# A change to a kernel

A Trainium2 kernel in raw Bass. Each change is traced through the code before it is run; then its result is given, and at the end why.

## The inputs

From the reference program:

~~~python
kernel_name = 'mk_early_fusion_d1_tok_img768_r4_259458'
~~~

The reference program's inputs, by name, type and shape:

~~~text
x: float32 [8, 3, 224, 224]
txt: float32 [8, 128, 192]
L0_tok_w: float32 [192, 768]
L0_tok_b: float32 [192]
L0_tok_cls_token: float32 [1, 1, 192]
L0_tok_pos_embedding: float32 [1, 730, 192]
L0_attn_W1: float32 [192, 384]
L0_attn_b1: float32 [384]
L0_attn_W2: float32 [192, 384]
L0_attn_b2: float32 [384]
L0_attn_conv_w: float32 [384, 1, 4]
L0_attn_conv_b: float32 [384]
L0_attn_Wf: float32 [384, 192]
L0_attn_bf: float32 [192]
L0_attn_A: float32 [384, 16]
L0_attn_WB: float32 [384, 16]
L0_attn_bB: float32 [16]
L0_attn_WC: float32 [384, 16]
L0_attn_bC: float32 [16]
L0_attn_WD: float32 [384, 384]
L0_attn_bD: float32 [384]
L0_attn_Dvec: float32 [384]
L0_ffn_phi: float32 [192, 64, 1]
L0_ffn_scale: float32 [1]
L0_ffn_w1: float32 [64, 192, 768]
L0_ffn_b1: float32 [64, 768]
L0_ffn_w2: float32 [64, 768, 192]
L0_ffn_b2: float32 [64, 192]
~~~

## The kernel

This version passes the check below. Parts that the changes do not touch are left out, as marked.

~~~python
from contextlib import ExitStack
import concourse.bass as bass
from concourse import mybir
F32 = mybir.dt.float32
F32R = mybir.dt.float32r
ALU = mybir.AluOpType
ACT = mybir.ActivationFunctionType
AX = mybir.AxisListType
B = 8
P = 128
D = 192
HALF = D // 2
HID = 384
CT = HID // P
TAPS = 4
GRID = 27
NPATCH = GRID * GRID
NIMG = NPATCH + 1
NTXT = 128
SEQ = NIMG + NTXT
BLOCKS = (GRID + 1) * GRID
CH = 3
TILES = 7
TOK = TILES * P
LASTP = NPATCH - 5 * P
CLS = 5 * P + LASTP
TXT0 = 6 * P
SPLIT = 430
LSPLIT = TOK // 2
EXP = 64
FF = 768
KJ = FF // P
GROUP = 8
NG = EXP // GROUP
PAIRS = GROUP // 2
# ... lines 36 to 42 stand in the diff
SEG = ((0, NIMG), (TXT0, TOK))
def now(x):
    return x() if callable(x) else x
def build(nc, xp, txt, wt, tb, cls, pos, w1, w2, chan, wf, bf, phi, scale, ew1, eb1, ew2, eb2, out):
    with ExitStack() as ctx:
        def sb(name, shape, dt=F32):
            return ctx.enter_context(nc.sbuf_tensor(name, shape, dt))
        def sem(name):
            return ctx.enter_context(nc.semaphore(name))
        H = sb("H", [P, B, TILES, D])
# ... lines 53 to 55 left out
        ident = sb("ident", [P, P])
# ... lines 57 to 60 left out
        base = stage_lo_at + EARLY * UNIT * 4
        end = now(nc.sbuf_usable_end)
        def arena():
            at = [base]
            def take(name, shape, dt=F32):
                size = 4
                for n in shape[1:]:
                    size *= n
                t = nc.alloc_sbuf_tensor_at(name, shape, dt, offset=at[0])
# ... lines 70 to 104 stand in the diff
        sd1 = one("sd1", [P, TILES])
        rs1 = one("rs1", [P, TILES])
# ... lines 107 to 131 left out
        SEL = two("SEL", [P, 96])
        YS = two("YS", [P, PAIRS, 2 * D])
        YB = two("YB", [P, B, D])
        low_lo = nc.alloc_sbuf_tensor_at("low_lo", [P, EARLY, UNIT], F32R, offset=stage_lo_at)
        low_hi = nc.alloc_sbuf_tensor_at("low_hi", [P, SLOTS - EARLY, UNIT], F32R, offset=base)
        def stage(s):
            return stage_lo[:, s, :] if s < EARLY else stage_hi[:, s - EARLY, :]
        def low(s):
            return low_lo[:, s, :] if s < EARLY else low_hi[:, s - EARLY, :]
        PS = ctx.enter_context(nc.psum_tensor("PS", [P, 8, 512], F32))
        def bank(i):
            return PS[:, i, :]
        def slot(first, t):
            return PS[:, first + t // 2 % 2, (t % 2) * 256:(t % 2) * 256 + D]
# ... lines 146 to 160 stand in the diff
        xb_done = [sem("xb_done0"), sem("xb_done1")]
        xb_used = [sem("xb_used0"), sem("xb_used1")]
        le_ready, max_ready, exp_done, pad_done, rec_done, d_ready = (sem(n) for n in ("le_ready", "max_ready", "exp_done", "pad_done", "rec_done", "d_ready"))
# ... lines 164 to 180 stand in the diff
        def hold(eng, held):
            eng.sem_inc(held, 1)
        def load_w1(sp, s, e0):
            dst = stage(s).rearrange("p (k h) -> p k h", k=3)
            sp.dma_start(dst[:, 0:2, :], ew1[bass.ds(e0, 2), 0:P, :].rearrange("e d h -> d e h")).then_inc(staged[s], 16)
            sp.dma_start(dst[0:64, 2, :], ew1[bass.ds(e0, 1), P:D, :].rearrange("e d h -> (e d) h")).then_inc(staged[s], 16)
            sp.dma_start(dst[64:P, 2, :], ew1[bass.ds(e0 + 1, 1), P:D, :].rearrange("e d h -> (e d) h")).then_inc(staged[s], 16)
        def load_w2(sp, s, e0):
            dst = stage(s).rearrange("p (c e n) -> p c e n", c=3, e=2)
# ... lines 190 to 195 stand in the diff
                n_const = [0]
                def const(dst, src):
                    sp.dma_start(dst, src).then_inc(in_const, 16)
                    n_const[0] += 1
                def load_x(b):
# ... lines 201 to 208 stand in the diff
                sp.dma_start(TBb[:, :], tb.unsqueeze(0).broadcast_to([P, D])).then_inc(in_pos, 16)
                sp.dma_start(CB[0:LASTP, :], tb.unsqueeze(0).broadcast_to([LASTP, D])).then_inc(in_pos, 16)
                sp.dma_start(CB[LASTP:LASTP + 1, :], cls).then_inc(in_pos, 16)
                const(H[:, :, 6, :], txt.rearrange("b p d -> p b d"))
                const(W12[:, :, 0:HID], w1.rearrange("(s q) h -> q s h", s=2))
                const(W12[:, :, HID:2 * HID], w2.rearrange("(s q) h -> q s h", s=2))
                const(CHAN[:, :, :], chan)
                const(Wf[:, :, :], wf.rearrange("(c p) d -> p c d", p=P))
                const(BF[:, :], bf.unsqueeze(0).broadcast_to([P, D]))
                const(PHI[:, :, :], phi.rearrange("(s q) n o -> q s (n o)", s=2))
                const(SC[:, :], scale.unsqueeze(0).broadcast_to([HALF, 1]))
                const(b1T[:, :, :], eb1)
                const(b2e[:, :], eb2)
# ... lines 222 to 232 stand in the diff
                nc.gpsimd.memset(ident[:, :], 0.0).then_inc(id_ready, 1)
                nc.gpsimd.memset(A[:, :, 0:TAPS - 1], 0.0).then_inc(a_pad, 1)
                nc.gpsimd.memset(AG[:, :, CLS + 1:TXT0], 0.0).then_inc(a_pad, 1)
                pool.wait_ge(id_ready, 1)
                nc.gpsimd.affine_select(out=ident[:, :], in_=ident[:, :], compare_op=ALU.not_equal, fill=1.0,
                                        base=0, pattern=[[-1, P]], channel_multiplier=1).then_inc(id_ready, 1)
                nc.gpsimd.memset(ones[:, :], 1.0).then_inc(id_ready, 1)
                pool.wait_ge(in_const, N_CONST)
# ... lines 241 to 268 left out
            def _(pe):
                def embed(b):
                    pe.wait_ge(in_x, b * 16 + 16)
                    for t in range(6):
                        m = P if t < 5 else LASTP
                        if t % 2 == 0:
                            wait(pe, emb_used, b * 3 + t // 4)
                        for c in range(CH):
                            for r in range(2):
                                at = r * GRID + t * P
                                mm = nc.tensor.matmul(slot(E_BANK, t)[0:m], X[:, c, at:at + m], Wt[:, c, r, :],
# ... lines 280 to 295 stand in the diff
                        c, half = i // 2, i % 2
# ... lines 297 to 304 stand in the diff
                    for t in range(TILES):
                        if t % 2 == 0:
                            wait(pe, wf_used, b * 4 + (t // 2 - 1))
                        for c in range(CT):
                            mm = nc.tensor.matmul(slot(F_BANK, t), AG[:, c, t * P:(t + 1) * P], Wf[:, c, :],
                                                  start=(c == 0), stop=(c == CT - 1))
# ... lines 311 to 348 stand in the diff
                def inputs_turn(s):
                    pe.wait_ge(xs_ready, s * 2)
                    pe.wait_ge(xb_used[0], uses_inputs(s))
                    hold(pe, held_pe)
# ... lines 353 to 368 stand in the diff
                        norm2_rows(b)
                    mixer_in(b, 2, 4)
                    if before:
                        logits(b)
                    mixer_in(b, 4, 6)
# ... lines 374 to 388 stand in the diff
                with pe.Fori(1, B - 1) as b:
                    step(b, True, True)
# ... lines 391 to 394 left out
                softmax_turns(B)
                inputs(B)
                inputs_turn(B)
            @block.scalar
            def _(act):
# ... lines 400 to 419 stand in the diff
                        wait(act, conv_done, b * CT)
                    for i in range(first, last):
                        c, half = i // 2, i % 2
                        lo, hi = (0, SPLIT) if half == 0 else (SPLIT, SEQ)
                        act.wait_ge(w_done, b * 12 + (i + 1))
                        nc.scalar.activation(A[:, c, TAPS - 1 + lo:TAPS - 1 + hi], bank(W_BANK + i % 2)[:, 0:hi - lo], ACT.Identity,
                                             bias=CHAN[:, c, TAPS + 1:TAPS + 2]).then_inc(a_ready, 1)
                        act.wait_ge(a_ready, b * 6 + (i + 1))
                        act.sem_inc(w_used, 1)
# ... lines 429 to 432 left out
                def keep_g(b):
                    for c in range(CT):
                        bias = CHAN[:, c, TAPS + 2:TAPS + 3]
                        act.wait_ge(w_done, b * 12 + (6 + 2 * c + 1))
                        src = bank(W_BANK)
                        nc.scalar.activation(AG[:, c, CLS:CLS + 1], src[:, 0:1], ACT.Silu, bias=bias)
                        nc.scalar.activation(AG[:, c, 0:SPLIT - 1], src[:, 1:SPLIT], ACT.Silu, bias=bias).then_inc(w_used, 1)
                        act.wait_ge(w_done, b * 12 + (6 + 2 * c + 2))
                        src = bank(W_BANK + 1)
                        nc.scalar.activation(AG[:, c, SPLIT - 1:NPATCH], src[:, 0:NIMG - SPLIT], ACT.Silu, bias=bias)
                        nc.scalar.activation(AG[:, c, TXT0:TOK], src[:, NIMG - SPLIT:SEQ - SPLIT], ACT.Silu, bias=bias).then_inc(w_used, 1)
                        act.wait_ge(w_used, b * 12 + (6 + 2 * c + 2))
                        act.sem_inc(g_ready, 1)
                def silu_conv(b):
                    for c in range(CT):
                        act.wait_ge(conv_done, b * CT + (c + 1))
# ... lines 449 to 459 stand in the diff
                    act.sem_inc(xb_used[0], 1)
                def root2_(b):
                    act.wait_ge(var2, b * 2 + 2)
# ... lines 463 to 478 stand in the diff
                def dispatch_exp(s):
                    act.wait_ge(max_ready, s * 4)
                    for i, (lo, hi) in enumerate(SEG):
                        nc.scalar.activation(LE[EXP:P, lo:hi], LE[EXP:P, lo:hi], ACT.Exp, bias=nmx[EXP:P, :],
                                             accum_out=es[EXP:P, i:i + 1]).then_inc(exp_done, 1)
# ... lines 484 to 490 stand in the diff
                    if before:
                        keep_x2t(b)
                    keep_a(b, 2, 4)
# ... lines 494 to 508 stand in the diff
                    if after:
                        keep_xnt(b + 1)
# ... lines 511 to 521 left out
            def _(dve):
                def row(b, t):
# ... lines 524 to 530 stand in the diff
                    for q in range(3):
                        wait(dve, emb_used, b * 3 + q)
                        dve.wait_ge(emb_done, b * 3 + (q + 1))
                        if q < 2:
                            nc.vector.tensor_tensor(rows(b, q), both(E_BANK, q), PB[:, 2 * q:2 * q + 2, :], ALU.add).then_inc(emb_used, 1)
                        else:
# ... lines 537 to 542 stand in the diff
                    dve.wait_ge(stats1, b * TILES + TILES)
                    hold(dve, held_dve)
                    for t in range(TILES):
                        nc.vector.bn_aggr(mv1[:, t, :], st1[:, t, :]).then_inc(mean1, 1)
                    dve.wait_ge(mean1, b * TILES + TILES)
# ... lines 548 to 556 stand in the diff
                        wait(dve, ag_ready, b * 9 + (3 * c - 6))
                        cv = CV[:, c, :]
                        nc.vector.tensor_scalar(cv, A[:, c, 0:SEQ], CHAN[:, c, 0:1], None, ALU.mult).then_inc(tap_done, 1)
                        for k in range(1, TAPS):
# ... lines 561 to 567 stand in the diff
                            nc.vector.bn_stats(st2[:, t, :], row(b, t)).then_inc(stats2, 1)
                    for q in range(4):
                        wait(dve, wf_used, b * 4 + q)
                        dve.wait_ge(wf_done, b * 4 + (q + 1))
                        if q < 3:
                            nc.vector.tensor_tensor(rows(b, q), both(F_BANK, q), rows(b, q), ALU.add).then_inc(wf_used, 1)
                        else:
                            nc.vector.tensor_tensor(row(b, 6), slot(F_BANK, 6), row(b, 6), ALU.add).then_inc(wf_used, 1)
                        if q > 0:
                            stats(2 * q - 2, 2 * q - 1)
                    dve.wait_ge(wf_used, b * 4 + 4)
                    hold(dve, held_dve)
                    stats(6)
                    dve.wait_ge(stats2, b * TILES + TILES)
                    hold(dve, held_dve)
                    for t in range(TILES):
                        nc.vector.bn_aggr(mv2[:, t, :], st2[:, t, :]).then_inc(mean2, 1)
# ... lines 585 to 590 stand in the diff
                    nc.vector.tensor_tensor(nr2[:, :], sd2[:, 1, :], rs2[:, :], ALU.mult).then_inc(len2, 1)
                    dve.wait_ge(len2, b * 5 + 2)
                    nc.vector.tensor_scalar(nq2[:, :], nr2[:, :], EPS_L2, None, ALU.max).then_inc(len2, 1)
                    dve.wait_ge(len2, b * 5 + 3)
                    nc.vector.reciprocal(ri2[:, :], nq2[:, :]).then_inc(len2, 1)
# ... lines 596 to 602 stand in the diff
                def dispatch_max(s):
                    dve.wait_ge(le_ready, s * 2)
                    for i, (lo, hi) in enumerate(SEG):
                        nc.vector.reduce_max(mx2[EXP:P, i:i + 1], LE[EXP:P, lo:hi], AX.X).then_inc(max_ready, 1)
# ... lines 607 to 609 left out
                    nc.vector.tensor_scalar(nmx[EXP:P, :], mxa[EXP:P, :], -1.0, None, ALU.mult).then_inc(max_ready, 1)
                def dispatch_scale(s):
# ... lines 612 to 615 left out
                    dve.wait_ge(rec_done, s * 2)
# ... lines 617 to 623 stand in the diff
                    nc.vector.tensor_tensor(CS[:, :, :], src, rmx[:, :].unsqueeze(2).broadcast_to([P, TILES, EXP]), ALU.subtract).then_inc(cs_ready, 1)
                    dve.wait_ge(cs_ready, s * 1)
                    dve.sem_inc(xb_used[0], 1)
                def combine_sum(s):
                    dve.wait_ge(ce_ready, s * 1)
                    nc.vector.reduce_sum(rsm[:, :], CE[:, :, 0:EXP], AX.X).then_inc(rsum_done, 1)
# ... lines 630 to 636 stand in the diff
                def keep_xt(s):
                    dve.wait_ge(xb_done[0], uses_inputs(s) + 1)
                    nc.vector.tensor_copy(XT[:, :, bass.ds(s - 1, 1), :].rearrange("p h o n -> p h (o n)"),
                                          bank(X_BANK)[:, 0:2 * EXP].rearrange("p (h n) -> p h n", h=2)).then_inc(xb_used[0], 1)
                dve.wait_ge(in_pos, 6 * 16)
                nc.vector.tensor_tensor(PB[:, 0:5, :], PB[:, 0:5, :], TBb[:, :].unsqueeze(1).broadcast_to([P, 5, D]), ALU.add).then_inc(pos_ready, 1)
                nc.vector.tensor_tensor(PB[0:LASTP + 1, 5, :], PB[0:LASTP + 1, 5, :], CB[0:LASTP + 1, :], ALU.add).then_inc(pos_ready, 1)
                dve.wait_ge(in_const, N_CONST)
                nc.vector.tensor_tensor(PSQ[:, :, :], PHI[:, :, :], PHI[:, :, :], ALU.mult).then_inc(phi_sq, 1)
                dve.wait_ge(phi_root, 1)
                nc.vector.tensor_scalar(pr[:, :], pn[:, :], EPS_L2, None, ALU.max).then_inc(phi_clip, 1)
                dve.wait_ge(phi_clip, 1)
                nc.vector.reciprocal(pn[:, :], pr[:, :]).then_inc(phi_rec, 1)
                dve.wait_ge(phi_rec, 1)
                nc.vector.tensor_scalar(pr[:, :], pn[:, :], SC[:, 0:1], None, ALU.mult).then_inc(phi_sc, 1)
                dve.wait_ge(phi_sc, 1)
                for s in range(2):
                    nc.vector.tensor_tensor(PHN[:, s, :].rearrange("p (r n) -> p r n", r=2), PHI[:, s, :].unsqueeze(1).broadcast_to([HALF, 2, EXP]),
# ... lines 655 to 674 stand in the diff
                with dve.Fori(1, B - 1) as b:
# ... lines 676 to 701 left out
        with nc.Block() as block:
            @block.sync
            def _(sp):
                def load(g, p, second):
                    k = unit_w2(g, p) if second else unit_w1(g, p)
                    wait(sp, w_spent, k * 3 - 21)
                    if second:
# ... lines 709 to 717 stand in the diff
                    for p in range(PAIRS):
                        load(g, p, False)
                        load(g, p, True)
                for p in range(PAIRS):
                    load(NG, p, True)
            @block.gpsimd
            def _(pool):
# ... lines 725 to 732 left out
                def send(g):
                    for p in range(PAIRS):
                        pool.wait_ge(ys_ready, g * PAIRS + (p + 1))
                        for k in range(2):
                            e = 2 * p + k
                            for r in range(2):
                                n = g * GROUP + e + EXP * r
                                dst = YB[n:n + 1, :, :]
# ... lines 741 to 746 left out
            def _(pe):
                def first(g, p):
# ... lines 749 to 752 left out
                    for c in range(3):
# ... lines 754 to 756 left out
                        for n in range(2):
                            cols = slice(n * HID, (n + 1) * HID)
                            for i, w in enumerate((WH[:, ring, cols], low(s)[:, c * CHUNK + n * HID:c * CHUNK + (n + 1) * HID])):
                                mm = nc.tensor.matmul(bank(H_BANK + n)[:, 0:HID], x, w,
                                                      start=(p == 0 and c == 0 and i == 0), stop=(p == PAIRS - 1 and c == 2 and i == 1))
                        mm.then_inc(w_spent, 1)
                def turn(g):
# ... lines 764 to 766 left out
                    for j in range(KJ):
                        at = (j % 3) * 96
                        mm = nc.tensor.matmul(bank(T_BANK + j // 3)[:, at:at + 96], hs[:, :, j], SEL[:, :], start=True, stop=True)
                        if j % 3 == 2:
                            mm.then_inc(t_done, 1)
                def second(g, p):
# ... lines 773 to 777 left out
                    for c in range(3):
                        pe.wait_ge(lo_done, k * 3 + (c + 1))
                        ring = (3 * s + c) % HIS
                        for j in range(2):
                            x = HH[:, 2 * c + j, :, :, :].rearrange("p e r b -> p (e r b)")
                            for i, w in enumerate((WH[:, ring, :], low(s)[:, c * CHUNK:(c + 1) * CHUNK])):
                                w = w.rearrange("p (e j d) -> p e j d", e=2, j=2)[:, :, j, :]
                                mm = nc.tensor.matmul(bank(Y_BANK + p % 2)[:, 0:2 * D], x, w,
# ... lines 786 to 841 left out
            def _(dve):
                def diagonal(g):
# ... lines 844 to 846 left out
                    for part in range(2):
                        for n, (r, s, k, at) in enumerate(((slice(0, P), 0, 0, 0), (slice(0, P), 0, 1, P + 16), (slice(0, 64), 1, 0, 2 * P), (slice(64, P), 1, 1, 2 * P + 16))):
                            src = x[r, s, :, :].rearrange("p b (q k) -> p q b k", k=2)[:, :, :, k]
# ... lines 850 to 959 left out
~~~

## The check

Each version is built for the chip and then run in the instruction-level simulator with its race detector on. The run must end, and the outputs must be finite and agree with the reference within bounds. A version can fail by a data race, a semaphore race, a deadlock, NaN or inf, wrong values, a read of memory that it has not written, or a refusal by the build. The simulator fills memory that was never written with NaN and refuses most reads of bytes that still belong to an earlier tile.

## Change 1, to the kernel above

~~~diff
--- before.py
+++ after.py
@@ -36,7 +36,10 @@
 UNIT = 3 * FF
 CHUNK = UNIT // 3
 SLOTS = 8
-EARLY = 3
+EARLY = 1
+SLOT_AFTER_EMBED = 2
+SLOT_AFTER_MIXER = 4
+SLOT_AFTER_CONV = 5
 HIS = 6
 EPS_LN = 1e-5
 EPS_L2 = 1e-12
@@ -70,35 +73,45 @@
                 at[0] += (size + 31) // 32 * 32
                 assert at[0] <= end, (name, at[0], end)
                 return t
+            take.at = at
             return take
         one = arena()
         X = one("X", [P, CH, BLOCKS])
         Wt = one("Wt", [P, CH, 2, D])
         PB = one("PB", [P, 6, D])
+        PHI = one("PHI", [HALF, 2, EXP])
+        assert one.at[0] >= base + SLOT_AFTER_EMBED * UNIT * 4
+        XNH = one("XNH", [HALF, 2, SEQ], F32R)
+        XNL = one("XNL", [HALF, 2, SEQ], F32R)
+        WLa = one.at[0]
         W12 = one("W12", [HALF, 2, 2 * HID])
+        W12L = nc.alloc_sbuf_tensor_at("W12L", [HALF, 2, 2 * HID], F32R, offset=WLa)
+        W12H = one("W12H", [HALF, 2, 2 * HID], F32R)
+        assert one.at[0] >= base + SLOT_AFTER_MIXER * UNIT * 4
+        A = one("A", [P, CT, TAPS - 1 + SEQ])
+        assert one.at[0] >= base + SLOT_AFTER_CONV * UNIT * 4
+        CV = one("CV", [P, CT, SEQ])
+        assert one.at[0] >= base + (SLOTS - EARLY) * UNIT * 4
         CHAN = one("CHAN", [P, CT, TAPS + 3])
         Wf = one("Wf", [P, CT, D])
         BF = one("BF", [P, D])
-        PHI = one("PHI", [HALF, 2, EXP])
         PHN = one("PHN", [HALF, 2, 2 * EXP])
         SC = one("SC", [HALF, 1])
         pn = one("pn", [HALF, EXP])
         pr = one("pr", [HALF, EXP])
         XN = one("XN", [P, TILES, D])
         XN2 = one("XN2", [P, TILES, D])
-        XNT = one("XNT", [HALF, 2, SEQ])
+        X2T = one("X2T", [HALF, 2, TOK])
         CB, TBb = XN[:, 0, :], XN[:, 1, :]
-        ones = XNT[:, 0, 0:HALF]
-        X2T = one("X2T", [HALF, 2, TOK])
+        ones = CV[0:HALF, 0, 0:HALF]
         PSQ = X2T[:, :, 0:EXP]
-        A = one("A", [P, CT, TAPS - 1 + SEQ])
-        CV = one("CV", [P, CT, SEQ])
         AG = one("AG", [P, CT, TOK])
         LE = one("LE", [P, TOK])
         DT = one("DT", [P, TILES, EXP])
         CS = one("CS", [P, TILES, EXP])
         CE = one("CE", [P, TILES, 2 * EXP])
         XS = one("XS", [EXP, 4 * EXP])
+        nm1 = one("nm1", [P, TILES])
         st1 = one("st1", [P, TILES, 6])
         mv1 = one("mv1", [P, TILES, 2])
         ve1 = one("ve1", [P, TILES])
@@ -146,15 +159,17 @@
         def both(first, q):
             return PS[:, first + q % 2, :].rearrange("p (t n) -> p t n", t=2)[:, :, 0:D]
         W_BANK, E_BANK, F_BANK, X_BANK = 0, 2, 4, 6
+        TURN1 = (E_BANK, E_BANK + 1, X_BANK, X_BANK + 1)
+        TURN2 = (F_BANK, F_BANK + 1, X_BANK, X_BANK + 1)
         H_BANK, T_BANK, Y_BANK, O_BANK = 0, 2, 4, 6
         in_const, in_pos, in_cls = sem("in_const"), sem("in_pos"), sem("in_cls")
-        in_x = sem("in_x")
+        in_x, in_wt, w12_hi, w12_lo = sem("in_x"), sem("in_wt"), sem("w12_hi"), sem("w12_lo")
         pos_ready, cls_ready, zeroed, id_ready, a_pad = (sem(n) for n in ("pos_ready", "cls_ready", "zeroed", "id_ready", "a_pad"))
         phi_sq, phi_sum, phi_root, phi_clip, phi_rec, phi_sc, phi_ready = (sem("phi" + n) for n in "abcdefg")
         emb_done, emb_used = sem("emb_done"), sem("emb_used")
         stats1, mean1, var1, root1, rstd1, norm1 = (sem(n) for n in ("stats1", "mean1", "var1", "root1", "rstd1", "norm1"))
         stats2, mean2, var2, root2, len2, norm2 = (sem(n) for n in ("stats2", "mean2", "var2", "root2", "len2", "norm2"))
-        xnt_ready, x2t_ready = sem("xnt_ready"), sem("x2t_ready")
+        turned, xnt_high, xnt_ready, x2t_ready = sem("turned"), sem("xnt_high"), sem("xnt_ready"), sem("x2t_ready")
         w_done, w_used, a_ready, g_ready = sem("w_done"), sem("w_used"), sem("a_ready"), sem("g_ready")
         tap_done, conv_done, silu_done, ag_ready = sem("tap_done"), sem("conv_done"), sem("silu_done"), sem("ag_ready")
         bf_added, wf_done, wf_used = sem("bf_added"), sem("wf_done"), sem("wf_used")
@@ -164,17 +179,21 @@
         rmax_done, dt_ready, cs_ready, ce_ready, rsum_done, xs_ready = (sem(n) for n in ("rmax_done", "dt_ready", "cs_ready", "ce_ready", "rsum_done", "xs_ready"))
         staged = [sem(f"staged{s}") for s in range(SLOTS)]
         held_pe, held_dve, held_pool = sem("held_pe"), sem("held_dve"), sem("held_pool")
-        PER_STEP = (9, 7)
+        PER_STEP = (7, 5)
         def uses(s, j):
             if isinstance(s, int) and s == B:
-                return 4 + PER_STEP[j] * (B - 1) - 2
-            return s * PER_STEP[j] + (4 - PER_STEP[j])
+                return 2 + PER_STEP[j] * (B - 1) - 1
+            return s * PER_STEP[j] + (2 - PER_STEP[j])
         def uses_norm1(b, j):
             if isinstance(b, int) and b < 2:
-                return 2 * b
-            return uses(b - 1, j) + (6 - j)
+                return b
+            return uses(b - 1, j) + (5 if j == 0 else 4)
+        def turns(b, norm):
+            if norm == 1:
+                return 2 * b if isinstance(b, int) and b < 2 else b * 4 - 2
+            return b * 4 + (4 if not isinstance(b, int) or b < B - 1 else 2)
         def uses_inputs(s):
-            return uses(s, 0) + (8 if not isinstance(s, int) or s < B - 1 else 6)
+            return uses(s, 0) + (6 if not isinstance(s, int) or s < B - 1 else 5)
         def wait(eng, s, n):
             if not isinstance(n, int) or n > 0:
                 eng.wait_ge(s, n)
@@ -190,6 +209,17 @@
             src = ew2[bass.ds(e0, 2), :, :].rearrange("e (p c j) d -> p c e (j d)", c=3, j=2)
             for c in range(3):
                 sp.dma_start(dst[:, c, :, :], src[:, c, :, :]).then_inc(staged[s], 16)
+        def turned_columns(q):
+            if q < 2:
+                return ((slice(1 + q * 256, 257 + q * 256), slice(0, 256)),)
+            if q == 2:
+                return ((slice(513, NIMG), slice(0, P + LASTP)), (slice(0, 1), slice(P + LASTP, P + LASTP + 1)))
+            return ((slice(NIMG, SEQ), slice(0, P)),)
+        def load_unit(sp, k):
+            if k < PAIRS or k % 2 == 0:
+                load_w1(sp, k, 2 * k if k < PAIRS else GROUP + k - PAIRS)
+            else:
+                load_w2(sp, k, k - PAIRS - 1)
         with nc.Block() as block:
             @block.sync
             def _(sp):
@@ -201,8 +231,8 @@
                     if not (isinstance(b, int) and b == 0):
                         sp.wait_ge(emb_done, b * 3)
                     sp.dma_start(X[:, :, :], xp[bass.ds(b, 1), :, :, :].rearrange("o p c n -> (o p) c n")).then_inc(in_x, 16)
+                sp.dma_start(Wt[:, :, :, :], wt).then_inc(in_wt, 16)
                 load_x(0)
-                const(Wt[:, :, :, :], wt)
                 sp.dma_start(PB[:, 0:5, :], pos[1:1 + 5 * P, :].rearrange("(t p) d -> p t d", p=P)).then_inc(in_pos, 16)
                 sp.dma_start(PB[0:LASTP, 5, :], pos[1 + 5 * P:NIMG, :]).then_inc(in_pos, 16)
                 sp.dma_start(PB[LASTP:LASTP + 1, 5, :], pos[0:1, :]).then_inc(in_pos, 16)
@@ -222,11 +252,23 @@
                 sp.wait_ge(pos_ready, 2)
                 sp.wait_ge(zeroed, 1)
                 sp.dma_start(H[LASTP:LASTP + 1, :, 5, :], PB[LASTP:LASTP + 1, 5, :].unsqueeze(1).broadcast_to([1, B, D])).then_inc(in_cls, 16)
-                for p in range(EARLY):
-                    load_w1(sp, p, 2 * p)
+                for k in range(EARLY):
+                    load_unit(sp, k)
                 with sp.Fori(1, B) as b:
                     load_x(b)
-            N_CONST = 11 * 16
+                sp.wait_ge(emb_used, B * 3)
+                for k in range(EARLY, EARLY + SLOT_AFTER_EMBED):
+                    load_unit(sp, k)
+                sp.wait_ge(w_done, B * 12)
+                for k in range(EARLY + SLOT_AFTER_EMBED, EARLY + SLOT_AFTER_MIXER):
+                    load_unit(sp, k)
+                sp.wait_ge(conv_done, B * CT)
+                for k in range(EARLY + SLOT_AFTER_MIXER, EARLY + SLOT_AFTER_CONV):
+                    load_unit(sp, k)
+                sp.wait_ge(ag_ready, B * CT * 3)
+                for k in range(EARLY + SLOT_AFTER_CONV, SLOTS):
+                    load_unit(sp, k)
+            N_CONST = 10 * 16
             @block.gpsimd
             def _(pool):
                 nc.gpsimd.memset(H[:, :, 5, :], 0.0).then_inc(zeroed, 1)
@@ -280,16 +322,16 @@
                                                       start=(c + r == 0), stop=(c == CH - 1 and r == 1))
                         if t % 2:
                             mm.then_inc(emb_done, 1)
-                def transposes(src, normed, count, n0):
+                def transposes(src, normed, count, banks, n0):
                     for q in range(4):
-                        j = q % 2
-                        wait(pe, xb_used[j], n0[j] + q // 2)
+                        if q >= 2:
+                            wait(pe, xb_used[q - 2], n0[q - 2])
                         for t in range(2 * q, min(2 * q + 2, TILES)):
                             pe.wait_ge(normed, count + t + 1)
                             for s in range(2):
                                 at = s * 256 + (t % 2) * P
-                                mm = nc.tensor.transpose(bank(X_BANK + j)[0:HALF, at:at + P], src[:, t, s * HALF:(s + 1) * HALF], ident[:, :])
-                        mm.then_inc(xb_done[j], 1)
+                                mm = nc.tensor.transpose(bank(banks[q])[0:HALF, at:at + P], src[:, t, s * HALF:(s + 1) * HALF], ident[:, :])
+                        mm.then_inc(turned if q < 2 else xb_done[q - 2], 1)
                 def mixer_in(b, first, last):
                     pe.wait_ge(xnt_ready, b * 5 + 5)
                     for i in range(first, last):
@@ -297,8 +339,9 @@
                         lo, hi = (0, SPLIT) if half == 0 else (SPLIT, SEQ)
                         wait(pe, w_used, b * 12 + (i - 1))
                         for s in range(2):
-                            mm = nc.tensor.matmul(bank(W_BANK + i % 2)[:, 0:hi - lo], W12[:, s, c * P:(c + 1) * P], XNT[:, s, lo:hi],
-                                                  start=(s == 0), stop=(s == 1))
+                            for k, (w, x) in enumerate(((W12H, XNH), (W12H, XNL), (W12L, XNH))):
+                                mm = nc.tensor.matmul(bank(W_BANK + i % 2)[:, 0:hi - lo], w[:, s, c * P:(c + 1) * P], x[:, s, lo:hi],
+                                                      start=(s + k == 0), stop=(s == 1 and k == 2))
                         mm.then_inc(w_done, 1)
                 def mixer_out(b):
                     pe.wait_ge(ag_ready, b * 9 + 9)
@@ -311,38 +354,38 @@
                         if t % 2 or t == TILES - 1:
                             mm.then_inc(wf_done, 1)
                 def norm2_rows(s):
-                    transposes(XN2, norm2, s * TILES - TILES, (uses(s, 0), uses(s, 1)))
+                    transposes(XN2, norm2, s * TILES - TILES, TURN2, (uses(s, 0), uses(s, 1)))
                 def logits(s):
                     pe.wait_ge(x2t_ready, s * 4)
                     for j in range(2):
-                        pe.wait_ge(xb_used[j], uses(s, j) + 2)
+                        pe.wait_ge(xb_used[j], uses(s, j) + 1)
                         for h in range(2):
                             mm = nc.tensor.matmul(bank(X_BANK + j)[:, 0:LSPLIT], PHN[:, h, :], X2T[:, h, j * LSPLIT:(j + 1) * LSPLIT],
                                                   start=(h == 0), stop=(h == 1))
                         mm.then_inc(xb_done[j], 1)
                 def logit_rows(s):
                     pe.wait_ge(le_ready, s * 2)
-                    pe.wait_ge(xb_used[0], uses(s, 0) + 3)
+                    pe.wait_ge(xb_used[0], uses(s, 0) + 2)
                     hold(pe, held_pe)
                     for t in range(TILES):
                         mm = nc.tensor.transpose(bank(X_BANK)[:, t * EXP:(t + 1) * EXP], LE[0:EXP, t * P:(t + 1) * P], ident[0:EXP, 0:EXP])
                     mm.then_inc(xb_done[0], 1)
                 def softmax_turns(s):
                     pe.wait_ge(d_ready, s * 1)
-                    pe.wait_ge(xb_used[1], uses(s, 1) + 3)
+                    pe.wait_ge(xb_used[1], uses(s, 1) + 2)
                     hold(pe, held_pe)
                     for t in range(TILES):
                         mm = nc.tensor.transpose(bank(X_BANK + 1)[:, t * EXP:(t + 1) * EXP], LE[EXP:P, t * P:(t + 1) * P], ident[EXP:P, EXP:P])
                     mm.then_inc(xb_done[1], 1)
                     pe.wait_ge(ce_ready, s * 1)
                     for j, tiles in ((0, range(0, 4)), (1, range(4, TILES))):
-                        pe.wait_ge(xb_used[j], uses(s, j) + 4)
+                        pe.wait_ge(xb_used[j], uses(s, j) + 3)
                         for t in tiles:
                             mm = nc.tensor.transpose(bank(X_BANK + j)[:, (t % 4) * P:(t % 4 + 1) * P], CE[:, t, :], ident[:, :])
                         mm.then_inc(xb_done[j], 1)
                 def inputs(s):
                     pe.wait_ge(dt_ready, s * 1)
-                    pe.wait_ge(xb_used[0], uses(s, 0) + 5)
+                    pe.wait_ge(xb_used[0], uses(s, 0) + 4)
                     for t in range(TILES):
                         mm = nc.tensor.matmul(bank(X_BANK)[0:EXP, 0:D], DT[:, t, :], XN2[:, t, :], start=(t == 0), stop=(t == TILES - 1))
                     mm.then_inc(xb_done[0], 1)
@@ -353,16 +396,18 @@
                     for h in range(2):
                         mm = nc.tensor.transpose(bank(X_BANK)[:, h * EXP:(h + 1) * EXP], XS[:, h * P:(h + 1) * P], ident[0:EXP, 0:EXP])
                     mm.then_inc(xb_done[0], 1)
+                pe.wait_ge(in_wt, 16)
+                embed(0)
                 pe.wait_ge(in_const, N_CONST)
                 pe.wait_ge(id_ready, 3)
                 pe.wait_ge(phi_sq, 1)
                 for s in range(2):
                     mm = nc.tensor.matmul(bank(W_BANK)[0:HALF, 0:EXP], ones[:, :], PSQ[:, s, :], start=(s == 0), stop=(s == 1))
                 mm.then_inc(phi_sum, 1)
-                embed(0)
-                transposes(XN, norm1, 0, (0, 0))
+                transposes(XN, norm1, 0, TURN1, (0, 0))
                 pe.wait_ge(phi_root, 1)
                 pe.wait_ge(phi_ready, 2)
+                pe.wait_ge(w12_lo, 1)
                 def step(b, before, after):
                     mixer_in(b, 0, 2)
                     if before:
@@ -374,15 +419,15 @@
                     if before:
                         logit_rows(b)
                     mixer_in(b, 6, 12)
-                    if before:
-                        softmax_turns(b)
                     if after:
                         embed(b + 1)
+                    if before:
+                        softmax_turns(b)
                     mixer_out(b)
                     if before:
                         inputs(b)
                     if after:
-                        transposes(XN, norm1, b * TILES + TILES, (uses_norm1(b + 1, 0), uses_norm1(b + 1, 1)))
+                        transposes(XN, norm1, b * TILES + TILES, TURN1, (uses_norm1(b + 1, 0), uses_norm1(b + 1, 1)))
                     if before:
                         inputs_turn(b)
                 step(0, False, True)
@@ -400,20 +445,20 @@
                 def root1_(b):
                     act.wait_ge(var1, b + 1)
                     nc.scalar.activation(sd1[:, :], ve1[:, :], ACT.Sqrt).then_inc(root1, 1)
+                def norm1_(b):
+                    act.wait_ge(rstd1, b * 2 + 2)
+                    for t in range(TILES):
+                        nc.scalar.activation(XN[:, t, :], H[:, bass.ds(b, 1), t, :].rearrange("p o d -> p (o d)"), ACT.Identity,
+                                             bias=nm1[:, t:t + 1], scale=rs1[:, t:t + 1]).then_inc(norm1, 1)
                 def keep_xnt(b):
                     for q in range(4):
-                        j = q % 2
-                        act.wait_ge(xb_done[j], uses_norm1(b, j) + (q // 2 + 1))
-                        src = bank(X_BANK + j)[0:HALF, :].rearrange("p (s n) -> p s n", s=2)
                         if q < 2:
-                            nc.scalar.activation(XNT[:, :, 1 + q * 256:1 + (q + 1) * 256], src, ACT.Identity).then_inc(xnt_ready, 1)
-                        elif q == 2:
-                            nc.scalar.activation(XNT[:, :, 513:NIMG], src[:, :, 0:P + LASTP], ACT.Identity).then_inc(xnt_ready, 1)
-                            nc.scalar.activation(XNT[:, :, 0:1], src[:, :, P + LASTP:P + LASTP + 1], ACT.Identity).then_inc(xnt_ready, 1)
+                            act.wait_ge(turned, turns(b, 1) + (q + 1))
                         else:
-                            nc.scalar.activation(XNT[:, :, NIMG:SEQ], src[:, :, 0:P], ACT.Identity).then_inc(xnt_ready, 1)
-                        act.wait_ge(xnt_ready, b * 5 + (q + 1 if q < 2 else q + 2))
-                        act.sem_inc(xb_used[j], 1)
+                            act.wait_ge(xb_done[q - 2], uses_norm1(b, q - 2) + 1)
+                        for dst, src in turned_columns(q):
+                            nc.scalar.activation(XNH[:, :, dst], bank(TURN1[q])[0:HALF, :].rearrange("p (s n) -> p s n", s=2)[:, :, src],
+                                                 ACT.Identity).then_inc(xnt_high, 1)
                 def keep_a(b, first, last):
                     if first == 0:
                         act.wait_ge(a_pad, 2)
@@ -449,11 +494,11 @@
                         nc.scalar.activation(CV[:, c, :], CV[:, c, :], ACT.Silu, bias=CHAN[:, c, TAPS:TAPS + 1]).then_inc(silu_done, 1)
                 def keep_combine(s):
                     for j, lo, hi in ((0, 0, 4 * P), (1, 4 * P, TOK)):
-                        act.wait_ge(xb_done[j], uses(s, j) + 5)
+                        act.wait_ge(xb_done[j], uses(s, j) + 4)
                         nc.scalar.activation(CTt[:, bass.ds(s - 1, 1), lo:hi].rearrange("p o n -> p (o n)"), bank(X_BANK + j)[:, 0:hi - lo],
                                              ACT.Identity).then_inc(xb_used[j], 1)
                 def keep_inputs(s):
-                    act.wait_ge(xb_done[0], uses(s, 0) + 6)
+                    act.wait_ge(xb_done[0], uses(s, 0) + 5)
                     nc.scalar.activation(XS[:, 0:D], bank(X_BANK)[0:EXP, 0:D], ACT.Identity).then_inc(xs_ready, 1)
                     nc.scalar.activation(XS[:, D:4 * EXP], bank(X_BANK)[0:EXP, P:D], ACT.Identity).then_inc(xs_ready, 1)
                     act.wait_ge(xs_ready, s * 2)
@@ -463,16 +508,19 @@
                     nc.scalar.activation(sd2[:, :, :], ve2[:, :, :], ACT.Sqrt).then_inc(root2, 1)
                 def keep_x2t(s):
                     for q in range(4):
-                        j = q % 2
                         cols = 256 if q < 3 else P
-                        act.wait_ge(xb_done[j], uses(s, j) + (q // 2 + 1))
-                        src = bank(X_BANK + j)[0:HALF, :].rearrange("p (s n) -> p s n", s=2)[:, :, 0:cols]
+                        if q < 2:
+                            act.wait_ge(turned, turns(s - 1, 2) + (q + 1))
+                        else:
+                            act.wait_ge(xb_done[q - 2], uses(s, q - 2) + 1)
+                        src = bank(TURN2[q])[0:HALF, :].rearrange("p (s n) -> p s n", s=2)[:, :, 0:cols]
                         nc.scalar.activation(X2T[:, :, q * 256:q * 256 + cols], src, ACT.Identity).then_inc(x2t_ready, 1)
-                        act.wait_ge(x2t_ready, s * 4 + (q - 3))
-                        act.sem_inc(xb_used[j], 1)
+                        if q >= 2:
+                            act.wait_ge(x2t_ready, s * 4 + (q - 3))
+                            act.sem_inc(xb_used[q - 2], 1)
                 def keep_logits(s):
                     for j in range(2):
-                        act.wait_ge(xb_done[j], uses(s, j) + 3)
+                        act.wait_ge(xb_done[j], uses(s, j) + 2)
                         nc.scalar.activation(LE[:, j * LSPLIT:(j + 1) * LSPLIT], bank(X_BANK + j)[:, 0:LSPLIT], ACT.Identity).then_inc(le_ready, 1)
                         act.wait_ge(le_ready, s * 2 + (j - 1))
                         act.sem_inc(xb_used[j], 1)
@@ -484,7 +532,9 @@
                 act.wait_ge(in_const, N_CONST)
                 act.wait_ge(phi_sum, 1)
                 nc.scalar.activation(pn[:, :], bank(W_BANK)[0:HALF, 0:EXP], ACT.Sqrt).then_inc(phi_root, 1)
+                nc.scalar.activation(W12H[:, :, :], W12[:, :, :], ACT.Identity).then_inc(w12_hi, 1)
                 root1_(0)
+                norm1_(0)
                 keep_xnt(0)
                 def step(b, before, after):
                     keep_a(b, 0, 2)
@@ -494,15 +544,17 @@
                     if before:
                         keep_logits(b)
                     keep_a(b, 4, 6)
+                    keep_g(b)
+                    silu_conv(b)
                     if before:
                         dispatch_exp(b)
                         combine_exp(b)
-                    keep_g(b)
-                    silu_conv(b)
+                    if after:
+                        root1_(b + 1)
                     if before:
                         keep_combine(b)
                     if after:
-                        root1_(b + 1)
+                        norm1_(b + 1)
                     root2_(b)
                     if before:
                         keep_inputs(b)
@@ -524,7 +576,7 @@
                     return H[:, bass.ds(b, 1), t, :].rearrange("p o d -> p (o d)")
                 def rows(b, q):
                     return H[:, bass.ds(b, 1), 2 * q:2 * q + 2, :].rearrange("p o t d -> p (o t) d")
-                def norm_in(b):
+                def norm_in(b, middle):
                     def stats(*tiles):
                         for t in tiles:
                             nc.vector.bn_stats(st1[:, t, :], row(b, t)).then_inc(stats1, 1)
@@ -537,6 +589,8 @@
                             nc.vector.tensor_tensor(row(b, 4), slot(E_BANK, 4), PB[:, 4, :], ALU.add)
                             nc.vector.tensor_tensor(row(b, 5)[0:LASTP], slot(E_BANK, 5)[0:LASTP], PB[0:LASTP, 5, :], ALU.add).then_inc(emb_used, 1)
                         stats(*((6,), (0, 1), (2, 3))[q])
+                        if q == 1 and middle:
+                            middle()
                     dve.wait_ge(emb_used, b * 3 + 3)
                     hold(dve, held_dve)
                     stats(4, 5)
@@ -548,9 +602,19 @@
                     nc.vector.tensor_scalar(ve1[:, :], mv1[:, :, 1], EPS_LN, None, ALU.add).then_inc(var1, 1)
                     dve.wait_ge(root1, b + 1)
                     nc.vector.reciprocal(rs1[:, :], sd1[:, :]).then_inc(rstd1, 1)
-                    dve.wait_ge(rstd1, b + 1)
-                    for t in range(TILES):
-                        nc.vector.tensor_scalar(XN[:, t, :], row(b, t), mv1[:, t, 0:1], rs1[:, t:t + 1], ALU.subtract, ALU.mult).then_inc(norm1, 1)
+                    dve.wait_ge(rstd1, b * 2 + 1)
+                    nc.vector.scalar_tensor_tensor(out=nm1[:, :], in0=mv1[:, :, 0], scalar=-1.0, in1=rs1[:, :], op0=ALU.mult, op1=ALU.mult).then_inc(rstd1, 1)
+                def keep_xnt(b):
+                    done = 0
+                    for q in range(4):
+                        for dst, src in turned_columns(q):
+                            done += 1
+                            dve.wait_ge(xnt_high, b * 5 + done)
+                            nc.vector.tensor_tensor(XNL[:, :, dst], bank(TURN1[q])[0:HALF, :].rearrange("p (s n) -> p s n", s=2)[:, :, src],
+                                                    XNH[:, :, dst].bitcast(F32), ALU.subtract).then_inc(xnt_ready, 1)
+                        if q >= 2:
+                            dve.wait_ge(xnt_ready, b * 5 + done)
+                            dve.sem_inc(xb_used[q - 2], 1)
                 def conv(b, channels):
                     for c in channels:
                         dve.wait_ge(a_ready, b * 6 + (2 * c + 2))
@@ -561,7 +625,7 @@
                             dve.wait_ge(tap_done, b * 9 + (3 * c + k))
                             mm = nc.vector.scalar_tensor_tensor(out=cv, in0=A[:, c, k:k + SEQ], scalar=CHAN[:, c, k:k + 1], in1=cv, op0=ALU.mult, op1=ALU.add)
                             mm.then_inc(tap_done if k < TAPS - 1 else conv_done, 1)
-                def norm_mid(b, before):
+                def norm_mid(b, before, after):
                     dve.wait_ge(bf_added, b + 1)
                     def stats(*tiles):
                         for t in tiles:
@@ -585,6 +649,8 @@
                     dve.wait_ge(mean2, b * TILES + TILES)
                     nc.vector.tensor_scalar(ve2[:, 0, :], mv2[:, :, 1], EPS_LN, None, ALU.add).then_inc(var2, 1)
                     nc.vector.tensor_scalar(ve2[:, 1, :], mv2[:, :, 1], float(D), None, ALU.mult).then_inc(var2, 1)
+                    if after:
+                        keep_xnt(b + 1)
                     dve.wait_ge(root2, b + 1)
                     nc.vector.reciprocal(rs2[:, :], sd2[:, 0, :]).then_inc(len2, 1)
                     dve.wait_ge(len2, b * 5 + 1)
@@ -596,7 +662,7 @@
                     dve.wait_ge(len2, b * 5 + 4)
                     nc.vector.tensor_tensor(sc2[:, :], rs2[:, :], ri2[:, :], ALU.mult).then_inc(len2, 1)
                     if before:
-                        dve.wait_ge(xb_done[0], uses(b, 0) + 6)
+                        dve.wait_ge(xb_done[0], uses(b, 0) + 5)
                     dve.wait_ge(len2, b * 5 + 5)
                     for t in range(TILES):
                         nc.vector.tensor_scalar(XN2[:, t, :], row(b, t), mv2[:, t, 0:1], sc2[:, t:t + 1], ALU.subtract, ALU.mult).then_inc(norm2, 1)
@@ -617,7 +683,7 @@
                     dve.wait_ge(pad_done, s * 1)
                     nc.vector.tensor_scalar(LE[EXP:P, :], LE[EXP:P, :], erec[EXP:P, :], None, ALU.mult).then_inc(d_ready, 1)
                 def combine_max(s):
-                    dve.wait_ge(xb_done[0], uses(s, 0) + 4)
+                    dve.wait_ge(xb_done[0], uses(s, 0) + 3)
                     src = bank(X_BANK)[:, 0:TILES * EXP].rearrange("p (t n) -> p t n", n=EXP)
                     nc.vector.reduce_max(rmx[:, :], src, AX.X).then_inc(rmax_done, 1)
                     dve.wait_ge(rmax_done, s * 1)
@@ -630,7 +696,7 @@
                     dve.wait_ge(rsum_done, s * 2 - 1)
                     nc.vector.reciprocal(RC[:, bass.ds(s - 1, 1), :].rearrange("p o t -> p (o t)"), rsm[:, :]).then_inc(rsum_done, 1)
                 def keep_dispatch(s):
-                    dve.wait_ge(xb_done[1], uses(s, 1) + 4)
+                    dve.wait_ge(xb_done[1], uses(s, 1) + 3)
                     nc.vector.tensor_copy(DT[:, :, :], bank(X_BANK + 1)[:, 0:TILES * EXP].rearrange("p (t n) -> p t n", n=EXP)).then_inc(dt_ready, 1)
                     dve.wait_ge(dt_ready, s * 1)
                     dve.sem_inc(xb_used[1], 1)
@@ -655,20 +721,26 @@
                                             pr[:, :].unsqueeze(1).broadcast_to([HALF, 2, EXP]), ALU.mult).then_inc(phi_ready, 1)
                 dve.wait_ge(pos_ready, 2)
                 dve.wait_ge(in_cls, 16)
-                norm_in(0)
+                norm_in(0, None)
+                dve.wait_ge(w12_hi, 1)
+                nc.vector.tensor_tensor(W12L[:, :, :], W12[:, :, :], W12H[:, :, :].bitcast(F32), ALU.subtract).then_inc(w12_lo, 1)
+                keep_xnt(0)
                 def step(b, before, after):
                     conv(b, (0, 1))
                     if before:
                         dispatch_max(b)
                         combine_max(b)
                     conv(b, (2,))
-                    if before:
+                    def scales():
                         dispatch_scale(b)
                         combine_sum(b)
+                    if after:
+                        norm_in(b + 1, scales if before else None)
+                    elif before:
+                        scales()
+                    if before:
                         keep_dispatch(b)
-                    if after:
-                        norm_in(b + 1)
-                    norm_mid(b, before)
+                    norm_mid(b, before, after)
                     if before:
                         keep_xt(b)
                 step(0, False, True)
@@ -709,9 +781,7 @@
                         load_w2(sp, slot_w2(g, p), g * GROUP + (2 * p - GROUP))
                     else:
                         load_w1(sp, slot_w1(g, p), g * GROUP + 2 * p)
-                for p in range(EARLY, PAIRS):
-                    load(0, p, False)
-                for p in range(PAIRS):
+                for p in range(PAIRS // 2, PAIRS):
                     load(1, p, False)
                     load(1, p, True)
                 with sp.Fori(2, NG) as g:
~~~

### Trace

1. Hunks in order.
 - Constants: `EARLY` 3→1, with three `SLOT_AFTER_*` thresholds.
 - Arena: PHI, XNH, XNL, W12/W12L (one address), W12H, A and CV are moved under the staged slots, `ones` aliases CV, and `nm1` is new.
 - Names: `TURN1` is banks 2,3,6,7 and `TURN2` is 4,5,6,7. New semaphores are `in_wt`, `w12_hi`, `w12_lo`, `turned`, `xnt_high`. `PER_STEP` becomes (7, 5), with new `uses*` and `turns`.
 - Sync queue: Wt goes on `in_wt`, units 1 to 7 load behind waits, `N_CONST` is 10*16.
 - PE: transposes use four banks, `mixer_in` has three F32R products, the bank counts shift, and `embed(0)` moves ahead of the phi matmuls. In `step`, embed precedes `softmax_turns`.
 - ACT: `norm1_` is new, `keep_xnt` writes XNH, W12H is made, and the step is reordered.
 - DVE: `norm_in` takes a `middle`, `nm1` and `keep_xnt` (XNL) are new, W12L is made.
 - Second block: the preload starts at `PAIRS // 2`.

2. Space and overlays. UNIT*4 = 9216 bytes. With rounding to 32: X 9088, Wt 4608, PB 4608, PHI 512 give 18816 ≥ 18432. XNH and XNL (6880 each) reach 32576, W12 38720, W12H 44864 ≥ 36864, A 55200 ≥ 46080, CV 65504 ≥ 64512. All four asserts hold. `base` drops by 18432 bytes while about 13 KiB is added, so growth is covered.

3. Do the early unit loads overwrite live bytes? Units 1,2 cover X, Wt, PB and part of PHI after `sp.wait_ge(emb_used, B * 3)`, that is 24, the last embed add; the PHI reads precede it on DVE. Units 3,4 follow `w_done` 96, the last reads of XNH, XNL, W12L. Unit 5 follows `conv_done` 24 (A). Units 6,7 follow `ag_ready` 72; the instructions raising it are left out. `conv` waits on `ag_ready, b * 9 + (3 * c - 6)` before rewriting CV, which fits three increments per channel.

4. Unit contents: `load_unit` gives k=4 → w1 of expert 8, k=5 → w2 of expert 0, k=6 → w1 of 10, k=7 → w2 of 2. The second block resumes g=1 at p=2. With `load_w2(..., g * GROUP + (2 * p - GROUP))` at p=0,1 the experts were 0 and 2, so nothing is lost or doubled.

5. Bank 6 counts per step: norm2 q2, logits, logit rows, combine turns, inputs, norm1 q2, inputs turn = 7. Bank 7: norm2 q3, logits, softmax, combine, norm1 q3 = 5. `uses(1, j)` = 2, matching the two norm1 turns of images 0 and 1. `uses(8, 0)` = 2+49-1 = 50, since step 7 has no norm1. `uses_norm1(2, 0)` = 2+5 = 7, the five uses before it in step 1 plus two. These agree.

6. `turned`: norm1 of 0 and 1 bring 4; `turns(0, 2)` = 4 for image 1's rows. `turns(2, 1)` = 6. `turns(7, 2)` = 30 = 16 + 14. Agreed.

7. Are banks 2 and 3 free when `transposes` writes them without a wait? `pe.wait_ge(normed, ...)` needs norm1, which needs `rstd1`, after all embed adds. The following embed comes after `mixer_in`, which needs `xnt_ready` b*5+5, so both readers are done. For banks 4 and 5, norm2 follows `wf_used`, and `pe.wait_ge(x2t_ready, s * 4)` precedes `mixer_out`.

8. Operands: W12L over W12 is an elementwise in-place subtract after `w12_hi`; `nm1` reads rs1 after `rstd1` b*2+1; ACT takes `[P,1]` scale and bias after b*2+2. `ones` in CV is read before `phi_root`, hence before conv writes CV.

9. Do ACT and DVE read bank 6 together? For q=2 ACT issues two activations, while DVE's first piece waits only for `xnt_high` b*5+3, the first of them. The second ACT read (column 217) may overlap DVE's read of columns 0:217. The Trainium skill's PSUM page says two engines on one bank and quadrant collide, reads against reads included. This is a possible bank conflict, at the first `keep_xnt(0)`, if execution gets there.

10. Prologue order on PE. The new order is `pe.wait_ge(in_wt, 16)`, `embed(0)`, then `in_const`, `id_ready`, `phi_sq`, and the matmuls ending in `mm.then_inc(phi_sum, 1)`. Can `embed(0)` finish before DVE reaches `norm_in(0)`? In it, `wait(pe, emb_used, b * 3 + t // 4)` at even t gives: t=0 → 0, no wait; t=2 → 0, no wait; t=4 → 1, an actual `wait_ge(emb_used, 1)`, since bank 2 is reused. PE therefore stops at t=4 until the first embed add is done.

11. Who raises `emb_used`? The printed increments are the adds in `norm_in`. DVE's prologue is: `in_pos`, PB adds, `in_const`, PSQ with `phi_sq`, then `dve.wait_ge(phi_root, 1)`, the reciprocal chain, `phi_ready`, `pos_ready`, `in_cls`, and only then `norm_in(0, None)`. So `emb_used` 1 lies behind `phi_root` on the same queue.

12. Who raises `phi_root`? ACT's `Sqrt` into pn, after `act.wait_ge(phi_sum, 1)`. And `phi_sum` is raised by PE after `embed(0)`. The cycle is: PE at t=4 needs `emb_used`; DVE needs `phi_root`; ACT needs `phi_sum`; PE has not issued it. Before the change the phi matmuls stood in front of `embed(0)`, so the ring was open. The DVE prologue is not moved by the diff, and the lines from `phi_root` to `norm_in(0)` are printed without a gap. Nothing closes this suspicion.

13. The steady state, for completeness: in `step`, embed(b+1) needs `emb_used` from q=0, which DVE adds before `scales`; ACT reaches `dispatch_exp` after `keep_g`, and `root1_` comes before `keep_combine`. That order does not form a ring.

14. Ranking. The prologue ring holds on every schedule and is reached within image 0's embedding. The bank 6 overlap comes after the embed and is only possible. The forecast is a deadlock: PE waits on `emb_used`, DVE on `phi_root`, ACT on `phi_sum`.

Verdict before the run: it deadlocks (chance of passing: 2 in 100).

### Result

The version deadlocked.

~~~text
DeadlockException: Deadlock detected!
simulate(): machine quiescent with 58 timeline(s) still parked — deadlock:
  core 0 I-1147: parked on SemWait { wait: SyncWait { sync_type: semaphore, id: 113, ant_name: Some("phib"), wait_mode: sem_ge_imm, wait_value: Some(1), wait_reg: None }, receive_overhead_ns: 8 }
  core 0 I-1648: parked on SemWait { wait: SyncWait { sync_type: semaphore, id: 114, ant_name: Some("phic"), wait_mode: sem_ge_imm, wait_value: Some(1), wait_reg: None }, receive_overhead_ns: 7 }
[cut]
~~~

## Trying a fix

Steps 10 to 12 found it. The message's wait for "phib" at 1 is ACT's on `phi_sum`, and "phic" at 1 is DVE's on `phi_root`; the remaining parked waits are cut. A repair must issue PE's phi matmuls before `embed(0)` stops at `emb_used` 1.

~~~diff
--- before.py
+++ after.py
@@ -398,5 +398,4 @@
                     mm.then_inc(xb_done[0], 1)
                 pe.wait_ge(in_wt, 16)
-                embed(0)
                 pe.wait_ge(in_const, N_CONST)
                 pe.wait_ge(id_ready, 3)
@@ -405,4 +404,5 @@
                     mm = nc.tensor.matmul(bank(W_BANK)[0:HALF, 0:EXP], ones[:, :], PSQ[:, s, :], start=(s == 0), stop=(s == 1))
                 mm.then_inc(phi_sum, 1)
+                embed(0)
                 transposes(XN, norm1, 0, TURN1, (0, 0))
                 pe.wait_ge(phi_root, 1)
~~~

The phi matmuls need only `in_const`, `id_ready` and `phi_sq`, none of which depends on the embedding. ACT then raises `phi_root`, DVE reaches `norm_in(0, None)`, and `embed(0)` gets `emb_used` 1. No count or address changes, and the phi sum uses bank 0 while the embedding uses banks 2 and 3. The remaining risk is a fault the deadlock hid, such as the overlapping bank 6 reads of step 9 or a left-out line; the printed counts agree. Chance of passing: 77 in 100.

The patched version failed with a data race.

~~~text
PsumBankConflict: PSUM bank conflict (core 0): DVE READ(PS) and the earlier Activation READ(PS) both use PSUM bank 6, partitions 0-31, and nothing orders them: the earlier instruction is Activation instruction #14 and engine DVE is only synchronized with Activation instructions through #13. Two engines may not access one 2048-byte PSUM bank within the same 32-partition quadrant at the same time, reads included and whether or not their bytes overlap (here partitions 0-95 on Activation and 0-95 on DVE): the bank is one single-ported RAM per partition and the hardware does not arbitrate. On trn2 the NEFF runs to completion and NRT reports TRAINIUM_NC_ERROR_TYPE_PSUM_COLLISION (NRT_EXEC_COMPLETED_WITH_ERR, code 1004), a colliding read can return corrupted data and a colliding Activation or DVE write is mostly dropped; measured for every pairing of a PE write, an Activation read or write and a DVE read or write in one block, clean across quadrants and across banks. Order the two with a semaphore wait, or put them on different banks. (neuron-cc's scheduler fences such pairs, in a pass conc
~~~

### A second try, on top of the first

The first fault is gone, and the conflict it hid, step 9's, now shows. Activation instruction #14, counted in printed order, is the second `XNH` copy at q=2: three up to `root1_`, seven in `norm1_`, two at q 0 and 1, then #13 and #14, both reading bank 6. DVE's first q=2 subtract waits for `xnt_high` 3, which #13 raises, so nothing orders its read after #14. The change's `keep_xnt` on DVE counts `done` per piece, while the bank is shared per q. A repair must wait, before any subtract of a q, for all its copies: counts 1, 2, 4, 5. Only q=2 has two pieces, and the one function serves every image. Nothing is needed on ACT, whose next copy reads bank 7. The message is cut after the fencing remark.

~~~diff
--- before.py
+++ after.py
@@ -608,7 +608,7 @@
                     done = 0
                     for q in range(4):
+                        done += len(turned_columns(q))
+                        dve.wait_ge(xnt_high, b * 5 + done)
                         for dst, src in turned_columns(q):
-                            done += 1
-                            dve.wait_ge(xnt_high, b * 5 + done)
                             nc.vector.tensor_tensor(XNL[:, :, dst], bank(TURN1[q])[0:HALF, :].rearrange("p (s n) -> p s n", s=2)[:, :, src],
                                                     XNH[:, :, dst].bitcast(F32), ALU.subtract).then_inc(xnt_ready, 1)
~~~

Both DVE reads of bank 6 now follow both ACT reads. The closing `xnt_ready` waits keep their targets 4 and 5, since `done` reaches the same totals, and five subtracts still raise it. No ring arises, because ACT issues both q=2 copies without waiting for DVE. `xb_used` then rises after both engines' reads. The remaining risk is a fault in the steady state, where ACT, DVE and PE were reordered, or in a left-out line. Chance of passing: 77 in 100.

The patched version passed the check.

The run confirms both hunks together; it was not on a chip. Each cures its fault, and the second adds only needed order. Given up: `embed(0)` again waits for `in_const`, `id_ready` and `phi_sq`, so its early start behind only `in_wt` and `in_x` is lost. "A repair must issue PE's phi matmuls before `embed(0)` stops" is too strong: DVE's wait for `phi_root` ahead of `norm_in(0, None)` is another place to open the ring. The second try's "A repair must wait, before any subtract of a q, for all its copies" is too strong as well: ACT's second copy at q=2 could instead wait for DVE's first subtract, or the reads could use different banks, as the message says.

## Why change 1 failed

The rule comes from the code: no wait in a cycle is ever met. Before the change PE issued the phi matmuls before `embed(0)`, which protected DVE's order. A chip would hang too (not run); the Trainium skill's page on debugging hangs lists unsatisfiable semaphore waits.

The second rule is step 9's: bank and quadrant need ordering, not columns. Previously ACT alone read the norm1 transposes, so its two copies from one bank were harmless.

The trace in hindsight. Steps 10 to 12 decide the deadlock: `emb_used` 1 at t=4, `phi_root` before `norm_in(0, None)` on DVE, and `phi_sum` after `embed(0)` on PE.

Step 9 holds as well, and the run of the first try settles it: the two reads of bank 6 are unordered. Step 14 rightly ranked it behind the ring. In the patched version `done += len(turned_columns(q))` makes DVE wait for `xnt_high` b*5+4 at q=2, after both ACT reads.

Step 6 is false where it says "for image 1's rows": `turns(0, 2)` serves `keep_x2t(1)`, whose `norm2` count starts at 0, so the rows are image 0's. The value 4 stands.

Step 3 rests on left-out lines for `ag_ready` 72 and says so.

To carry over. When a change moves a block earlier on one engine's queue, list each semaphore wait inside that block and check that the engine which raises it does not first wait for something the moved block now precedes. When a second engine begins to read a PSUM bank, check that each of its reads is ordered, in either direction, against all the other engine's reads of that bank in the same quadrants, not only against those of the columns it needs.
